# Graph layer with weighted edges, then a routed two-expert feed-forward

A Trainium2 kernel in raw Bass, and a series of changes to it. Each change is traced through the code, then its result is given.

The kernel walks 16 groups of 512 rows, each in 32 steps, with `adj` streamed by SP into the 8-slot `chunk` ring. DVE masks and squares a chunk and ACT takes its logarithm and inverse between them; PE transposes it into one of three `tp` tiles, ACT's `weigh` turns that into a `wT` slot, and PE's `products` accumulates `msg` times `wT` into `acc`. After a group's last product DVE's `gate_sum` copies `acc` to `accT`, and `gate_slot` calls on PE, ACT and DVE carry out normalisation and routing during the next group, or after the loop for the last one. Routed rows then pass through the expert units and are combined. Counting semaphores order the engines against each other; `weighted` and `added` start with a preset of `WSLOTS`, so their waits express how far one engine may run ahead of the other.

## The inputs

The reference program's inputs, by name, type and shape:

~~~text
x: float32 [8192, 128]
adj: float32 [8192, 8192]
L0_gnn_W: float32 [128, 128]
L0_gnn_B: float32 [128]
L0_ffn_gate_w: float32 [128, 16]
L0_ffn_gate_b: float32 [16]
L0_ffn_w1: float32 [16, 128, 256]
L0_ffn_b1: float32 [16, 256]
L0_ffn_w2: float32 [16, 256, 128]
L0_ffn_b2: float32 [16, 128]
L0_ffn_gamma: float32 [128]
L0_ffn_beta: float32 [128]
~~~

## The kernel

This version passes the check below. Parts that the changes do not touch are left out, as marked.

~~~python
import math
import concourse.bass as bass
from concourse import mybir
from contextlib import ExitStack
F32 = mybir.dt.float32
I32 = mybir.dt.int32
U32 = mybir.dt.uint32
ALU = mybir.AluOpType
ACT = mybir.ActivationFunctionType
AX = mybir.AxisListType
P = 128
EPS = 1e-5
TINY = 1e-18
PEAK = math.exp(-2.0)
def gnn_moe_kernel(nc, x, adj, gnn_w, gnn_b, gate_w, gate_b, w1, b1, w2, b2, gamma, beta, out):
    N, D = x.shape
    E, _, F = w1.shape
    FT = F // P
    K = 2
    TB = 4
    ROWS = TB * P
    GROUPS = N // ROWS
    JC = 512
    CHUNKS = N // JC
    RING = 8
    PAIRS = JC // (2 * P)
    PPG = CHUNKS * PAIRS
    STEPS = GROUPS * PPG
    WSLOTS = 3
    TSLOTS = 3
    X_PARTS = RING // 2
    BEHIND = 2
    PARTS_OF = GROUPS // X_PARTS
    SQUARE_LEAD, LOG_LEAD, MASK_LEAD = 2, 4, 6
    assert PAIRS == 2 and CHUNKS % RING == 0 and RING % 2 == 0
    BATCHES = (8, 6, 2)
    TILES = (2, 2, 1)
    UR = [t * P for t in TILES]
    UW = max(UR)
    FIRST = [sum(BATCHES[:b]) for b in range(len(BATCHES) + 1)]
    assert FIRST[-1] == GROUPS
    REGION = [n * ROWS + u for n, u in zip(BATCHES, UR)]
    BASE = [sum(E * r + u for r, u in zip(REGION[:b], UR)) for b in range(len(BATCHES) + 1)]
    UNITS = [K * n * ROWS // u + E for n, u in zip(BATCHES, UR)]
    UNIT0 = [sum(UNITS[:b]) for b in range(len(BATCHES) + 1)]
    NU = UNIT0[-1]
    MOST = max(UNITS)
    KB = K * TB
    W1, W2, B2, B1 = 0, F, F + FT * D, F + FT * D + D
    BLOB = B1 + FT
    adj_v = adj.rearrange("(g b p) j -> p g b j", b=TB, p=P)
    out_v = out.rearrange("(g b p) d -> p g b d", b=TB, p=P)
    x_v = x.rearrange("(t p) d -> p t d", p=P)
    rows_in = nc.dram_tensor("rows_in", [BASE[-1], D], F32).ap()
    rows_out = [nc.dram_tensor(f"rows_out{b}", [n * UR[b], D], F32).ap() for b, n in enumerate(UNITS)]
    y_kept = nc.dram_tensor("y_kept", [GROUPS, P, TB * D], F32).ap()
    ctx = ExitStack()
    with ctx:
        def sb(name, shape, dt=F32):
            return ctx.enter_context(nc.sbuf_tensor(name, shape, dt))
        def sem(name):
            return ctx.enter_context(nc.semaphore(name))
        chunk = sb("chunk", [P, RING, TB, JC])
        wT = sb("wT", [P, WSLOTS, 2 * ROWS])
        msg = sb("msg", [P, N // P, D])
        xs = sb("xs", [P, N // P, D])
        blobs = sb("blobs", [P, E, BLOB])
        gws = sb("gws", [P, E])
        wgs = sb("wgs", [P, D])
        bg_bc = sb("bg_bc", [P, D])
        gb_bc = sb("gb_bc", [P, E])
        gamma_bc = sb("gamma_bc", [P, D])
        beta_bc = sb("beta_bc", [P, D])
        ident = sb("ident", [P, P])
        ones = sb("ones", [P, P])
        before = sb("before", [P, P])
        eps = sb("eps", [P, 1])
        zeros = sb("zeros", [P, UW // P * D])
# ... lines 79 to 84 left out
        y = sb("y", [P, TB, D])
        yT = sb("yT", [P, ROWS])
        accT = yT
        stats = sb("stats", [P, TB, 6])
# ... lines 89 to 121 left out
        SLOTS, RIN, RT, HT, RO, BACK, ZS, FIN = 4, 8, 3, 3, 4, 4, 3, 2
        ring = chunk[:, :, :, :].rearrange("p r b j -> p (r b j)")
        def carve(start, n, width):
            return [ring[:, start + i * width:start + (i + 1) * width] for i in range(n)]
        slots = carve(0, SLOTS, BLOB)
        RIN_AT = SLOTS * BLOB
        RT_AT = RIN_AT + RIN * UW
        HT_AT = RT_AT + RT * UW
        RO_AT = HT_AT + HT * FT * UW
        HALF = RING // 2 * TB * JC
# ... lines 132 to 136 left out
        back = [t.rearrange("p (k d) -> p k d", k=KB) for t in carve(HALF, BACK, KB * D)]
        zs = [t.rearrange("p (b d) -> p b d", b=TB) for t in carve(HALF + BACK * KB * D, ZS, ROWS)]
        fin = [t.rearrange("p (b d) -> p b d", b=TB) for t in carve(HALF + BACK * KB * D + ZS * ROWS, FIN, ROWS)]
        tp = [ctx.enter_context(nc.psum_tensor(f"tp{i}", [P, 2 * ROWS], F32)) for i in range(TSLOTS)]
        acc = ctx.enter_context(nc.psum_tensor("acc", [P, ROWS], F32))
        misc = ctx.enter_context(nc.psum_tensor("misc", [P, ROWS], F32))
        T_BANK, H_BANK, O_BANK = [tp[(STEPS - i) % TSLOTS] for i in (3, 2, 1)]
        t_bank = [T_BANK[:, i * ROWS:i * ROWS + UW] for i in range(2)]
        h_bank = [H_BANK[:, i * ROWS:i * ROWS + FT * UW] for i in range(2)]
        o_bank = [O_BANK[:, i * ROWS:i * ROWS + UW] for i in range(2)]
        loaded = [sem(f"chunk_loaded{i}") for i in range(RING)]
        weights_in = sem("weights_in")
# ... lines 149 to 157 left out
        turned = sem("turned")
        weighted = sem("weighted")
        added = sem("added")
        accT_out = sem("accT_out")
# ... lines 162 to 200 left out
        AT_ONCE = 16
        W_DMAS = 8 + FT
        POOL_CONSTS = 7 + len(BATCHES)
        CONSTS = POOL_CONSTS + 1
        MISC = 4
        SETUP_MISC = 2
        def batch_at(i):
            return max(b for b in range(len(BATCHES)) if UNIT0[b] <= i)
        GATE_PACE = 1
        TABLE_AT, PADS_AT = 28, 47
        TAIL_TABLES = len(BATCHES) - 1
        COMBINE_WAIT, COMBINE_PACE, COMBINE_LONG = 8, 6, 10
        starts = []
        for b, n in enumerate(BATCHES):
            for _ in range(n):
                at = UNIT0[b + 1] + COMBINE_WAIT
                pace = COMBINE_PACE if starts and UR[batch_at(starts[-1])] > P else COMBINE_LONG
                starts.append(max(at, starts[-1] + pace) if starts else at)
        LAST = starts[-1] + COMBINE_LONG + 2
        def batch_of(u):
            return max(b for b in range(len(BATCHES)) if UNIT0[b] <= u)
        def row(t):
            return t.rearrange("(a d) -> a d", a=1).partition_broadcast(P)
        def rows(t, g):
            return t[:, g * TB:(g + 1) * TB, :] if len(t.shape) == 3 else t[:, g * TB:(g + 1) * TB]
        @block.sync
        def _(sp):
            def load(g, c):
                sp.dma_start(chunk[:, c % RING, :, :],
                             adj_v[:, g, :, c * JC:(c + 1) * JC]).then_inc(loaded[c % RING], 16)
# ... lines 231 to 251 left out
            def store_y(g):
                sp.wait_ge(ln_ready, g + 1)
                sp.dma_start(y_kept[g, :, :], y[:, :, :].rearrange("p b d -> p (b d)")).then_inc(y_stored, 16)
            region_ends, unit_rows = {}, {}
            def pad(b, e):
                if e == 0:
                    sp.wait_ge(ends_ready, b + 1)
                    sp.wait_ge(zeros_ok, 2)
                    _, values = nc.values_load_multi_w_load_instructions(
                        ends[0:1, b, :], engines=[mybir.EngineType.SP], min_val=0, max_val=BASE[-1] - UW,
                        skip_runtime_bounds_check_because="a region's start plus the rows counted in it")
                    region_ends.update(zip(range(E), values))
                sp.dma_start(rows_in[bass.ds(region_ends[e], UR[b]), :].rearrange("(p t) d -> p (t d)", t=TILES[b]),
                             zeros[:, 0:UR[b]]).then_inc(padded, 16)
            for g in range(GROUPS):
                for c in range(CHUNKS):
                    if g == GROUPS - 1 and c + RING >= CHUNKS:
                        break
                    sp.wait_ge(turned, (g * CHUNKS + c + 1) * PAIRS)
                    n = c + RING
                    load(g + n // CHUNKS, n % CHUNKS)
                    if c == 6 and g:
                        store_y(g - 1)
                    for b in range(TAIL_TABLES):
                        if g == FIRST[b + 1] + 1 and c < E // 2:
                            pad(b, 2 * c)
                            pad(b, 2 * c + 1)
# ... lines 279 to 296 left out
            def store_rows(u):
                b = batch_of(u)
                sp.wait_ge(ro_ready, u + 1)
                at = (u - UNIT0[b]) * UR[b]
                sp.dma_start(rows_out[b][at:at + UR[b], :].rearrange("(p t) d -> p (t d)", t=TILES[b]),
                             ro[u % RO][:, 0:UR[b]]).then_inc(ro_out[u % RO], 16)
            def load_z(g):
                if g == 0:
                    sp.wait_ge(y_stored, (GROUPS - 1) * 16)
                if g == GROUPS - 1:
                    sp.wait_ge(y_stored, GROUPS * 16)
                if g >= ZS:
                    sp.wait_ge(fin_ready, g - ZS + 1)
                sp.dma_start(zs[g % ZS].rearrange("p b d -> p (b d)"), y_kept[g, :, :]).then_inc(z_in[g % ZS], 16)
            def store_out(g):
                sp.wait_ge(fin_ready, g + 1)
                sp.dma_start(out_v[:, g, :, :], fin[g % FIN]).then_inc(stored[g % FIN], 16)
            sp.wait_ge(turned, (GROUPS - 1) * PPG + PPG - RING // 2 * PAIRS)
            for u in range(RIN):
                load_rows(u)
# ... lines 317 to 334 left out
        def _(pool):
            pool.memset(ident[:, :], 0.0).then_inc(blank, 1)
            pool.memset(before[:, :], 1.0).then_inc(blank, 1)
            pool.memset(ones[:, :], 1.0).then_inc(const_ok, 1)
            pool.memset(eps[:, :], EPS).then_inc(const_ok, 1)
            pool.wait_ge(blank, 2)
            pool.affine_select(out=ident[:, :], in_=ident[:, :], compare_op=ALU.not_equal, fill=1.0,
                               base=0, pattern=[[-1, P]], channel_multiplier=1).then_inc(const_ok, 1)
            pool.affine_select(out=before[:, :], in_=before[:, :], compare_op=ALU.is_gt, fill=0.0,
                               base=0, pattern=[[1, P]], channel_multiplier=-1).then_inc(const_ok, 1)
            pool.memset(zeros[:, :], 0.0).then_inc(zeros_ok, 1)
            pool.memset(pool_carrier[:, :], 0.0).then_inc(zeros_ok, 1)
            pool.iota(iota_e[:, :], pattern=[[1, E]], base=0, channel_multiplier=0,
                      allow_small_or_imprecise_dtypes=True).then_inc(const_ok, 1)
            for b in range(len(BATCHES)):
                pool.iota(region0[:, b, :], pattern=[[REGION[b], E]], base=BASE[b], channel_multiplier=0,
                          allow_small_or_imprecise_dtypes=True).then_inc(const_ok, 1)
            pool.iota(unit_steps[:, :], pattern=[[P, max(BATCHES) * TB]], base=0, channel_multiplier=0,
                      allow_small_or_imprecise_dtypes=True).then_inc(const_ok, 1)
            pool.iota(unit_no[:, :], pattern=[[1, MOST]], base=0, channel_multiplier=0,
                      allow_small_or_imprecise_dtypes=True).then_inc(const_ok, 1)
            pool.wait_ge(zeros_ok, 2)
            for b in range(len(BATCHES)):
                pool.dma_start(rows_in[BASE[b + 1] - UR[b]:BASE[b + 1], :].rearrange("(p t) d -> p (t d)", t=TILES[b]),
                               zeros[:, 0:UR[b]]).then_inc(spare_zero, 16)
            def carry():
                pool.tensor_tensor(pool_carrier[0:1, 0:1], pool_carrier[0:1, 1:2], pool_carrier[0:1, 2:3],
                                   ALU.mult).then_inc(carried, 1)
            for g in range(GROUPS):
                if g:
                    pool.wait_ge(carried, g)
                pool.wait_ge(rows_ready, g + 1)
                carry()
                for k in range(K):
                    for b in range(TB):
                        pool.indirect_dma_start(
                            rows_in, bass.IndirectOffsetOnAxis(row_now[:, k, b:b + 1].bitcast(U32), 0),
                            y[:, b, :], None).then_inc(scattered, 16)
            def results_there(b):
                for i in range(RO):
                    pool.wait_ge(ro_out[i], UNIT0[b + 1] // RO * 16)
            for b, n in enumerate(BATCHES):
                for g in range(FIRST[b], FIRST[b + 1]):
                    pool.wait_ge(carried, GROUPS + g)
                    if g == FIRST[b]:
                        results_there(b)
                        pool.wait_ge(idx_ready, b + 1)
                    if g >= BACK:
                        pool.wait_ge(back_free, g - BACK + 1)
                    carry()
                    for kb in range(KB):
                        pool.indirect_dma_start(
                            back[g % BACK][:, kb, :], None, rows_out[b],
                            bass.IndirectOffsetOnAxis(row_back[:, g, kb:kb + 1].bitcast(U32), 0)).then_inc(back_in[g % BACK], 16)
        @block.scalar
        def _(act):
            act.preload_act_table_set("natural_log_exp_and_others")
            act.sem_inc(weighted, WSLOTS)
            act.wait_ge(const_ok, CONSTS)
            def slot(c):
                return chunk[:, c % RING, :, :]
            def log(g, c):
                act.wait_ge(masked, g * CHUNKS + c + 1)
                act.activation(slot(c), slot(c), ACT.Ln, bias=TINY).then_inc(logged, 1)
            def invert(g, c):
                act.wait_ge(logged, g * CHUNKS + c + 1)
                act.activation(slot(c), slot(c), ACT.Exp, scale=-1.0).then_inc(inverted, 1)
            def weigh(g, m):
                act.wait_ge(turned, g * PPG + m + 1)
                act.wait_ge(added, g * PPG + m + 1)
                act.activation(wT[:, (g * PPG + m) % WSLOTS, :], tp[(g * PPG + m) % TSLOTS][:, :], ACT.Exp, scale=-2.0).then_inc(weighted, 1)
            def guess(j, i):
                act.wait_ge(mv_ready, j + 1)
                act.activation(lnv[:, :], mv_now[:, i, :, 1], ACT.Ln, bias=eps[:, 0:1]).then_inc(lnv_ready, 1)
                act.wait_ge(lnv_ready, j + 1)
                act.activation(rs[:, i, :], lnv[:, :], ACT.Exp, scale=-0.5).then_inc(guessed, 1)
            def gate_slot(g, m):
                if m == 4:
                    guess(GROUPS + g, 0)
                if m == 16:
                    act.wait_ge(diff_ready, g + 1)
                    act.activation(ed[:, :], dv[:, :], ACT.Exp).then_inc(exp_ready, 1)
            def keep_turned(j):
                act.wait_ge(misc_full, j * SETUP_MISC + 1)
                act.activation(yT[:, :], misc[:, :], ACT.Copy).then_inc(misc_read, 1)
            for c in range(2):
                log(0, c)
                invert(0, c)
            for j in range(2):
                guess(j, 0)
            keep_turned(0)
            for c in range(2, LOG_LEAD):
                log(0, c)
                invert(0, c)
            for g in range(GROUPS):
                for m in range(PPG):
                    c, k = divmod(m, PAIRS)
                    weigh(g, m)
                    if g == 0 and k == 1 and c + 1 < GROUPS:
                        keep_turned(c + 1)
                    turn, i = divmod(m, 2 * PAIRS)
                    n = 2 * turn + i % 2 + LOG_LEAD
                    if not (g == GROUPS - 1 and n >= CHUNKS):
                        (log if i < 2 else invert)(g + n // CHUNKS, n % CHUNKS)
                    if g:
                        gate_slot(g - 1, m - BEHIND)
                    elif k == 0 and c + 2 < GROUPS:
                        guess(c + 2, 0)
            def copy_rows(u):
                act.wait_ge(rin_turned, u + 1)
                if u >= RT:
                    act.wait_ge(hid_full, u - RT + 1)
                n = UR[batch_of(u)]
                act.activation(rT[u % RT][:, 0:n], t_bank[u % 2][:, 0:n], ACT.Copy).then_inc(rT_ready, 1)
            def relu_hidden(u):
                act.wait_ge(hid_full, u + 1)
                if u >= HT:
                    act.wait_ge(o_full, u - HT + 1)
                n = UR[batch_of(u)]
                for t in range(FT):
                    ins = act.activation(hT[u % HT][:, t * n:(t + 1) * n], h_bank[u % 2][:, t * n:(t + 1) * n],
                                         ACT.Relu, bias=slots[u % SLOTS][:, B1 + t:B1 + t + 1])
                ins.then_inc(hT_ready, 1)
            def combine_slot(g, m):
                i = g % 2
                if m == 4:
                    guess(2 * GROUPS + g, i)
                if m == 7:
                    act.wait_ge(rs_ready, g + 1)
                    for b in range(TB):
                        ins = act.activation(zs[g % ZS][:, b, :], zs[g % ZS][:, b, :], ACT.Identity,
                                             bias=shift[:, i, b:b + 1], scale=rs[:, i, b:b + 1])
                    ins.then_inc(zn_ready, 1)
            copy_rows(0)
            copy_rows(1)
            relu_hidden(0)
            for i in range(LAST):
                if i + 2 < NU:
                    copy_rows(i + 2)
                if i + 1 < NU:
                    relu_hidden(i + 1)
                if i % GATE_PACE == 0:
                    gate_slot(GROUPS - 1, i // GATE_PACE)
                for g in range(GROUPS):
                    combine_slot(g, i - starts[g])
        @block.vector
        def _(dve):
            steps = [0]
            def done(ins):
                steps[0] += 1
                ins.then_inc(vec, 1)
            def need():
                dve.wait_ge(vec, steps[0])
            def link(ins):
                done(ins)
                need()
            def slot(c):
                return chunk[:, c % RING, :, :]
            def mask(g, c):
                dve.wait_ge(loaded[c % RING], (g * (CHUNKS // RING) + c // RING + 1) * 16)
                dve.scalar_tensor_tensor(out=slot(c), in0=slot(c), scalar=1.0, in1=slot(c),
                                         op0=ALU.is_lt, op1=ALU.mult).then_inc(masked, 1)
            def square(g, c):
                dve.wait_ge(inverted, g * CHUNKS + c + 1)
                dve.scalar_tensor_tensor(out=slot(c), in0=slot(c), scalar=2.0, in1=slot(c),
                                         op0=ALU.subtract, op1=ALU.mult).then_inc(squared, 1)
            def row_stats(src):
                for b in range(TB):
                    ins = dve.bn_stats(stats[:, b, :], src[:, b, :])
                done(ins)
            def row_moments(i):
                need()
                for b in range(TB):
                    ins = dve.bn_aggr(mv_now[:, i, b, :], stats[:, b, :])
                ins.then_inc(mv_ready, 1)
            def refine(j, i, to):
                dve.wait_ge(guessed, j + 1)
                link(dve.scalar_tensor_tensor(out=nt[:, :], in0=mv_now[:, i, :, 1], scalar=EPS, in1=rs[:, i, :],
                                              op0=ALU.add, op1=ALU.mult))
                link(dve.tensor_tensor(nt[:, :], nt[:, :], rs[:, i, :], ALU.mult))
                link(dve.tensor_scalar(nt[:, :], nt[:, :], -0.5, 1.5, ALU.mult, ALU.add))
                done(dve.tensor_tensor(to, rs[:, i, :], nt[:, :], ALU.mult))
            dve.sem_inc(misc_read, 1)
            dve.wait_ge(x_in, 2 * 16)
            dve.tensor_scalar(wgs[:, :], wgs[:, :], PEAK, None, ALU.mult).then_inc(scaled, 1)
# ... lines 520 to 528 left out
            def norm_stats(j):
                dve.wait_ge(x_part[j // PARTS_OF], 16)
                row_stats(rows(xs, j))
                row_moments(0)
            def norm_rows(j):
                refine(j, 0, rows(rstd, j))
            def keep_messages(j):
                dve.wait_ge(misc_full, j * SETUP_MISC + 2)
                need()
                for b in range(TB):
                    ins = dve.scalar_tensor_tensor(out=rows(msg, j)[:, b, :], in0=misc[:, b * D:(b + 1) * D],
                                                   scalar=rows(rstd, j)[:, b:b + 1], in1=bg_bc[:, :],
                                                   op0=ALU.mult, op1=ALU.add)
                ins.then_inc(misc_read, 1)
            def message_slot(m):
                c, k = divmod(m, PAIRS)
                if k == 0 and c + 2 < GROUPS:
                    norm_stats(c + 2)
                if k == 1 and c + 2 < GROUPS:
                    norm_rows(c + 2)
                if k == 1 and c + 1 < GROUPS:
                    keep_messages(c + 1)
            norm_stats(0)
# ... lines 552 to 557 left out
            for c in range(SQUARE_LEAD):
                square(0, c)
            def gate_sum(g):
                dve.wait_ge(added, (g + 1) * PPG + WSLOTS)
                dve.tensor_copy(accT[:, :], acc[:, :]).then_inc(accT_out, 1)
            def gate_slot(g, m):
                results = SETUP_MISC * GROUPS + g * MISC
                if m == 2:
# ... lines 566 to 643 left out
            def table_slot(b, m):
                n, most = BATCHES[b], BATCHES[b] * ROWS // UR[b]
                first = region0[:, b, :]
                if m == 0:
# ... lines 648 to 680 left out
                    need()
                    done(dve.reduce_sum(u_e, many, AX.X))
                if m == 7:
                    need()
                    done(dve.tensor_tensor(many, many, units_of[0:1, :].unsqueeze(1).to_broadcast([1, UNITS[b], E]), ALU.mult))
                if m == 8:
                    need()
                    done(dve.reduce_sum(u_s, many, AX.X))
                if m == 9:
                    need()
                    dve.tensor_scalar(e_tab[:, now], u_e, float(E - 1), None, ALU.min).then_inc(table_ready, 1)
                    done(dve.tensor_tensor(u_s, unit_no[:, 0:UNITS[b]], u_s, ALU.subtract))
                if m == 10:
                    need()
                    done(dve.tensor_scalar(u_e, u_e, float(REGION[b]), float(BASE[b]), ALU.mult, ALU.add))
                if m == 11:
                    need()
                    done(dve.scalar_tensor_tensor(out=u_s, in0=u_s, scalar=float(UR[b]), in1=u_e, op0=ALU.mult, op1=ALU.add))
                if m == 12:
                    need()
                    dve.tensor_scalar(r_tab[:, now], u_s, float(BASE[b + 1] - UR[b]), None, ALU.min).then_inc(table_ready, 1)
                    done(dve.tensor_scalar(moves[:, :], units_of[:, :], float(UR[b]), -float(REGION[b]), ALU.mult, ALU.add))
                wide = [P, n * KB, E - 1]
                moved = work[:, 0:n * KB * (E - 1)].rearrange("p (r e) -> p r e", e=E - 1)
                flat = row_all[:, FIRST[b]:FIRST[b + 1], :].rearrange("p g k -> p (g k)")
                if m == 13:
                    need()
                    done(dve.tensor_tensor(moved, flat.unsqueeze(2).to_broadcast(wide),
                                           first[:, 1:E].unsqueeze(1).to_broadcast(wide), ALU.is_ge))
                if m == 14:
                    need()
                    done(dve.tensor_tensor(moved, moved, moves[:, 0:E - 1].unsqueeze(1).to_broadcast(wide), ALU.mult))
                if m == 15:
                    need()
                    done(dve.reduce_sum(move[:, 0:n * KB], moved, AX.X))
                if m == 16:
                    need()
                    dve.scalar_tensor_tensor(out=row_back[:, FIRST[b]:FIRST[b + 1], :].rearrange("p g k -> p (g k)"),
                                             in0=flat, scalar=-float(BASE[b]), in1=move[:, 0:n * KB],
                                             op0=ALU.add, op1=ALU.add).then_inc(idx_ready, 1)
            for g in range(GROUPS):
                if g == 1:
                    dve.wait_ge(weights_in, W_DMAS * 16)
                    dve.tensor_tensor(upto_e[:, :, :], iota_e[:, :].unsqueeze(2).to_broadcast([P, E, E]),
                                      iota_e[:, :].unsqueeze(1).to_broadcast([P, E, E]), ALU.is_ge)
                    done(dve.tensor_copy(nexts[:, :], region0[:, 0, :]))
                for m in range(PPG):
                    if g and m == BEHIND:
                        gate_sum(g - 1)
                    turn, k = divmod(m, 2 * PAIRS)
                    n = 2 * turn + k // 2 + (MASK_LEAD if k % 2 == 0 else SQUARE_LEAD)
                    if not (g == GROUPS - 1 and n >= CHUNKS):
                        (mask if k % 2 == 0 else square)(g + n // CHUNKS, n % CHUNKS)
                    if g == 0:
                        message_slot(m)
                    else:
                        gate_slot(g - 1, m - BEHIND)
                    for b in range(TAIL_TABLES):
                        if g == FIRST[b + 1] + 1:
                            table_slot(b, m)
            experts = {}
            def fetch(u):
                b = batch_of(u)
                if u == UNIT0[b]:
                    dve.wait_ge(table_ready, 2 * b + 2)
                if u == UNIT0[b] or u % AT_ONCE == 0:
                    upper = min(u // AT_ONCE * AT_ONCE + AT_ONCE, UNIT0[b + 1])
                    _, values = nc.values_load_multi_w_load_instructions(
                        e_tab[0:1, u:upper], engines=[mybir.EngineType.DVE], min_val=0, max_val=E - 1,
                        skip_runtime_bounds_check_because="a count of experts, clamped to the last one")
                    experts.update(zip(range(u, upper), values))
                if u >= SLOTS:
                    dve.wait_ge(ro_ready, u - SLOTS + 1)
                dve.tensor_copy(slots[u % SLOTS], blobs[:, bass.ds(experts[u], 1), :].rearrange("p a f -> p (a f)")).then_inc(slot_full, 1)
            def add_bias(u):
                dve.wait_ge(o_full, u + 1)
                if u >= RO:
                    dve.wait_ge(ro_out[u % RO], u // RO * 16)
                n, t = UR[batch_of(u)], TILES[batch_of(u)]
                dve.tensor_tensor(ro[u % RO][:, 0:n].rearrange("p (t d) -> p t d", t=t),
                                  o_bank[u % 2][:, 0:n].rearrange("p (t d) -> p t d", t=t),
                                  slots[u % SLOTS][:, B2:B2 + D].unsqueeze(1).to_broadcast([P, t, D]),
                                  ALU.add).then_inc(ro_ready, 1)
            def combine_slot(g, m):
                i, z = g % 2, zs[g % ZS]
                if m == 0:
                    dve.wait_ge(z_in[g % ZS], (g // ZS + 1) * 16)
                    dve.wait_ge(back_in[g % BACK], (g // BACK + 1) * KB * 16)
                if m in (0, 1):
                    if m == 1:
                        need()
                    for b in range(TB):
                        ins = dve.scalar_tensor_tensor(out=z[:, b, :], in0=back[g % BACK][:, m * TB + b, :],
                                                       scalar=rows(share, g)[:, b, m:m + 1], in1=z[:, b, :],
                                                       op0=ALU.mult, op1=ALU.add)
                    done(ins)
                if m == 2:
                    need()
                    dve.sem_inc(back_free, 1)
                    row_stats(z)
                if m == 3:
                    row_moments(i)
                if m == 5:
# ... lines 784 to 791 left out
                if m == 9:
# ... lines 793 to 795 left out
                    dve.tensor_tensor(fin[g % FIN], z, rows(xs, g), ALU.add).then_inc(fin_ready, 1)
            dve.wait_ge(turned, (GROUPS - 1) * PPG + PPG - RING // 2 * PAIRS)
            for u in range(2):
                fetch(u)
            gate_sum(GROUPS - 1)
            for i in range(LAST):
                if 1 <= i <= NU:
# ... lines 803 to 805 left out
                if i % GATE_PACE == 0:
                    gate_slot(GROUPS - 1, i // GATE_PACE)
                table_slot(len(BATCHES) - 1, i - TABLE_AT)
                for g in range(GROUPS):
                    combine_slot(g, i - starts[g])
        @block.tensor
        def _(pe):
            pe.sem_inc(added, WSLOTS)
            pe.wait_ge(const_ok, CONSTS)
            pe.wait_ge(scaled, 1)
            pe.matmul(misc[:, 0:D], ones[:, :], wgs[:, :], start=True, stop=True).then_inc(mean_full, 1)
            def turn_rows(src):
                for b in range(TB):
                    ins = pe.transpose(misc[:, b * P:(b + 1) * P], src[:, b, :], ident[:, :])
                ins.then_inc(misc_full, 1)
            def message_turn(j):
                pe.wait_ge(misc_read, 1 + j * SETUP_MISC)
                pe.wait_ge(x_part[j // PARTS_OF], 16)
                turn_rows(rows(xs, j))
            def message_products(j):
                pe.wait_ge(misc_read, 1 + j * SETUP_MISC + 1)
                for b in range(TB):
                    ins = pe.matmul(misc[:, b * D:(b + 1) * D], yT[:, b * P:(b + 1) * P], wgs[:, :],
                                    start=True, stop=True)
                ins.then_inc(misc_full, 1)
            pe.wait_ge(centred, 1)
            message_turn(0)
            message_products(0)
            def gate_slot(g, m):
                results = 1 + SETUP_MISC * GROUPS + g * MISC
                if m == 1:
                    pe.wait_ge(accT_out, g + 1)
                    pe.wait_ge(misc_read, results)
                    for b in range(TB):
                        ins = pe.transpose(misc[:, b * P:(b + 1) * P], accT[:, b * P:(b + 1) * P], ident[:, :])
                    ins.then_inc(misc_full, 1)
                if m == 7:
                    pe.wait_ge(ln_ready, g + 1)
                    turn_rows(y)
                if m == 10:
                    pe.wait_ge(misc_read, results + 2)
                    for b in range(TB):
                        ins = pe.matmul(misc[:, b * E:(b + 1) * E], yT[:, b * P:(b + 1) * P], gws[:, :],
                                        start=True, stop=True)
                    ins.then_inc(misc_full, 1)
                if m == 17:
                    pe.wait_ge(hot_ready, g + 1)
                    flat = both[:, :, :].rearrange("p b e -> p (b e)")
                    pe.matmul(misc[:, 0:TB * E], before[:, :], flat, start=True, stop=False, skip_group_check=True)
                    for d in range(1, TB):
                        pe.matmul(misc[:, d * E:TB * E], ones[:, :], flat[:, 0:(TB - d) * E], start=False,
                                  stop=(d == TB - 1), skip_group_check=True)
                    for b in range(TB):
                        ins = pe.matmul(misc[:, TB * E:(TB + 1) * E], ones[:, :], flat[:, b * E:(b + 1) * E],
                                        start=(b == 0), stop=(b == TB - 1), skip_group_check=True)
                    ins.then_inc(misc_full, 1)
            def products(g, m):
                pe.wait_ge(weighted, WSLOTS + g * PPG + m + 1)
                if g and m == 0:
                    pe.wait_ge(accT_out, g)
                if g == 0 and m % PAIRS == 0:
                    pe.wait_ge(misc_read, 1 + (m // PAIRS + 1) * SETUP_MISC)
                for k in range(2):
                    n = 2 * m + k
                    ins = pe.matmul(acc[:, :], msg[:, n, :], wT[:, (g * PPG + m) % WSLOTS, k * ROWS:(k + 1) * ROWS],
                                    start=(n == 0), stop=(n == 2 * PPG - 1))
                ins.then_inc(added, 1)
            for g in range(GROUPS):
                if g == 1:
                    pe.wait_ge(weights_in, W_DMAS * 16)
                for m in range(PPG):
                    c, k = divmod(m, PAIRS)
                    s = g * PPG + m
                    if k == 0:
                        pe.wait_ge(squared, g * CHUNKS + c + 1)
                    if s >= TSLOTS:
                        pe.wait_ge(weighted, WSLOTS + s + 1 - TSLOTS)
                    for t in range(2):
                        for b in range(TB):
                            j = (2 * k + t) * P
                            ins = pe.transpose(tp[s % TSLOTS][:, t * ROWS + b * P:t * ROWS + (b + 1) * P],
                                               chunk[:, c % RING, b, j:j + P], ident[:, :])
                    ins.then_inc(turned, 1)
                    if s >= BEHIND:
                        products(*divmod(s - BEHIND, PPG))
                    if g == 0 and c + 1 < GROUPS:
                        (message_turn if k == 0 else message_products)(c + 1)
                    if g:
                        gate_slot(g - 1, m - BEHIND)
            for m in range(PPG - BEHIND, PPG):
                products(GROUPS - 1, m)
            def turn_tile(u):
                pe.wait_ge(rin_full[u % RIN], (u // RIN + 1) * 16)
                if u >= 2:
                    pe.wait_ge(rT_ready, u - 1)
                for t in range(TILES[batch_of(u)]):
                    ins = pe.transpose(t_bank[u % 2][:, t * P:(t + 1) * P], rin[u % RIN][:, t * D:(t + 1) * D], ident[:, :])
                ins.then_inc(rin_turned, 1)
            def hidden(u):
                pe.wait_ge(slot_full, u + 1)
                pe.wait_ge(rT_ready, u + 1)
                if u >= 2:
                    pe.wait_ge(hT_ready, u - 1)
                n = UR[batch_of(u)]
                for t in range(FT):
                    ins = pe.matmul(h_bank[u % 2][:, t * n:(t + 1) * n],
                                    slots[u % SLOTS][:, W1 + t * P:W1 + (t + 1) * P], rT[u % RT][:, 0:n],
                                    start=True, stop=True)
                ins.then_inc(hid_full, 1)
            def output(u):
                pe.wait_ge(hT_ready, u + 1)
                if u >= 2:
                    pe.wait_ge(ro_ready, u - 1)
                n = UR[batch_of(u)]
                for r in range(0, n, P):
                    for t in range(FT):
                        ins = pe.matmul(o_bank[u % 2][:, r:r + D], hT[u % HT][:, t * n + r:t * n + r + P],
                                        slots[u % SLOTS][:, W2 + t * D:W2 + (t + 1) * D],
                                        start=(t == 0), stop=(t == FT - 1))
                ins.then_inc(o_full, 1)
            turn_tile(0)
            turn_tile(1)
            hidden(0)
            for i in range(NU):
                if i + 2 < NU:
                    turn_tile(i + 2)
                if i + 1 < NU:
                    hidden(i + 1)
                output(i)
                if i % GATE_PACE == 0:
                    gate_slot(GROUPS - 1, i // GATE_PACE)
_INS = ['x', 'adj', 'L0_gnn_W', 'L0_gnn_B', 'L0_ffn_gate_w', 'L0_ffn_gate_b', 'L0_ffn_w1', 'L0_ffn_b1',
        'L0_ffn_w2', 'L0_ffn_b2', 'L0_ffn_gamma', 'L0_ffn_beta']
_OUTS = [((8192, 128), 'float32')]
def kernel(**inputs):
    import numpy as _np
    import concourse.bacc as _bacc
# ... lines 943 to 946 left out
    for name in _INS:
        a = _np.ascontiguousarray(inputs[name])
        arrays[f"in_{name}_dram"] = a
        args.append(nc.dram_tensor(f"in_{name}_dram", a.shape, _mybir.dt.from_np(a.dtype), kind="ExternalInput").ap())
    for i, (shape, dtype) in enumerate(_OUTS):
        dt = _mybir.dt.from_np(_np.dtype(dtype))
        args.append(nc.dram_tensor(f"out_{i}_dram", shape, dt, kind="ExternalOutput").ap())
# ... lines 954 to 958 left out
~~~

## The check

Each version is built for the chip and then run in the instruction-level simulator with its race detector on. The run must end, and the outputs must be finite and agree with the reference within bounds. A version can fail by a data race (a PSUM bank conflict among them), a semaphore race, a deadlock, NaN or inf, wrong values, a read of memory that it has not written, or a refusal by the build. The simulator fills memory that was never written with NaN and refuses most reads of bytes that still belong to an earlier tile.

## Change 1, to the kernel above

~~~diff
--- before.py
+++ after.py
@@ -867,7 +867,7 @@
                     pe.wait_ge(misc_read, 1 + (m // PAIRS + 1) * SETUP_MISC)
                 for k in range(2):
                     n = 2 * m + k
-                    ins = pe.matmul(acc[:, :], msg[:, n, :], wT[:, (g * PPG + m) % WSLOTS, k * ROWS:(k + 1) * ROWS],
+                    ins = pe.matmul(acc[:, :], msg[:, n, :], wT[:, m % WSLOTS, k * ROWS:(k + 1) * ROWS],
                                     start=(n == 0), stop=(n == 2 * PPG - 1))
                 ins.then_inc(added, 1)
             for g in range(GROUPS):
~~~

The change makes `products` pick its `wT` slot by `m % WSLOTS`, while `weigh` still picks by `(g * PPG + m) % WSLOTS`. Two things are to be checked: whether the `weighted` and `added` waits protect the slot that `products` reads until its matmuls finish, and whether that slot is the one `weigh` filled for the same step in every group.

Let s be `g * PPG + m`. `products` waits for `weighted` at WSLOTS + s + 1, and the preset is 3, so weighs 0 to s have ended. `weigh` of step s waits for `added` at s + 1, which, less the preset of 3, means products 0 to s - 3 have ended. Both counts protect slot s % 3: step s fills it, and step s - 3 was its previous reader.

PPG is 32, and 32 % 3 = 2. In group 0 the two index expressions agree. At g = 1, m = 0, step 32, `weigh` fills slot 2 while `products` reads slot 0. Slot 0 belongs to steps 30 and 33. The `weigh` of step 33 needs `turned` at 34 and `added` at 34, so it may start once product 30 has ended. Of the weighs, the matmul of step 32 has waited for those through 32, and its wait for `accT_out` at 1 rests on product 31, so on weigh 31. Nothing orders its read of `wT` slot 0 against the write of step 33, in either direction: a data race. The read also names another step's weights, a second fault, but the unordered pair is met at that very read, before any output is compared.

Verdict: it fails with a data race.

Result: the version failed with a data race.

~~~text
RaceCondition: Single-core race (core 0)
READ(wT) without proper synchronization with prior op WRITE(wT) which is Activation instruction #123, but this READ is only synchronized with Activation instructions through #121.
Prior Instruction I-3410 : ACT Activation wait:S[added]>=34 out=[dt.float32@wT_set:[[3072, 128], [1, 1024]]] in=[dt.float32@tp0_set:[[1024, 128], [1, 1024]], 0, -2, 0] func=ActivationFunctionType.Exp  update:S[weighted]++1
Current Instruction I-12318 :  PE Matmult wait:S[accT_out]>=1 out=[dt.float32@acc_set:[[512, 128], [1, 512]]] in=[dt.float32@wT_set:[[3072, 128], [1, 512]], dt.float32@msg_set:[[8192, 128], [1, 128]]] start_tensor_calc=True stop_tensor_calc=False tile_size=(128, 128) tile_position=(0, 0) 
~~~

## Change 2, to the kernel above

~~~diff
--- before.py
+++ after.py
@@ -886,8 +886,8 @@
                             ins = pe.transpose(tp[s % TSLOTS][:, t * ROWS + b * P:t * ROWS + (b + 1) * P],
                                                chunk[:, c % RING, b, j:j + P], ident[:, :])
                     ins.then_inc(turned, 1)
-                    if s >= BEHIND:
-                        products(*divmod(s - BEHIND, PPG))
+                    if m:
+                        products(g, m - 1)
                     if g == 0 and c + 1 < GROUPS:
                         (message_turn if k == 0 else message_products)(c + 1)
                     if g:
~~~

The change makes the tensor loop call `products(g, m - 1)` whenever `m` is nonzero, in place of the call two steps behind, and leaves the closing loop over `PPG - BEHIND` as it is. Two things are to be checked: whether each `wT` slot is filled when `products` reads it one step behind, and whether every step's `products` runs exactly once, so that `added` reaches the count `gate_sum` awaits.

At PE step s the new call handles step s - 1 and waits for `weighted` at 3 + s. With the preset of 3 that means weighs 0 to s - 1, so the slot is filled. That `weigh` needs `turned` at s, raised by transposes PE issued one step earlier. The fill order holds.

Within one group m runs from 1 to 31, so `products` covers steps 0 to 30. Step 31 has no call at m = 0 of the next group; the closing loop serves only group 15, where it would also repeat step 30. After group 0, `added` stands at 3 + 31 = 34. At step 2 of group 1 DVE enters `gate_sum(0)` and waits for 1 × 32 + 3 = 35. At step 1 of group 1 PE enters `products(1, 0)` and waits for `accT_out` at 1, which only `gate_sum(0)` raises. PE, stopped there, has raised `turned` to 34, so `weigh(1, 2)`, waiting for 35, stops ACT, and SP stops waiting for 36. DVE needs an increment PE will never issue, and PE needs DVE: a deadlock. The repeated step 30 lies far beyond this point.

Verdict: it deadlocks.

Result: the version deadlocked.

~~~text
DeadlockException: Deadlock detected!
simulate(): machine quiescent with 26 timeline(s) still parked — deadlock:
  core 0 I-111: parked on SemWait { wait: SyncWait { sync_type: semaphore, id: 121, ant_name: Some("turned"), wait_mode: sem_ge_imm, wait_value: Some(36), wait_reg: None }, receive_overhead_ns: 0 }
  core 0 I-12305: parked on DeviceAcquire { device: Engine { engine: PE, component: WAIT_STAGE }, role: OTHER, parts: DeviceParts { mask: 65535, mode: 0 } }
  core 0 I-12305: parked on SemWait { wait: SyncWait { sync_type: semaphore, id: 124, ant_name: Some("accT_out"), wait_mode: sem_ge_imm, wait_value: Some(1), wait_reg: None }, receive_overhead_ns: 29 }
  core 0 I-12306: parked on DeviceAcquire { device: Engine { engine: PE, component: WAIT_STAGE }, role: OTHER, parts: DeviceParts { mask: 65535, mode: 0 } }
[cut]
~~~

## Change 3, to the kernel above

~~~diff
--- before.py
+++ after.py
@@ -724,9 +724,9 @@
                     dve.tensor_tensor(upto_e[:, :, :], iota_e[:, :].unsqueeze(2).to_broadcast([P, E, E]),
                                       iota_e[:, :].unsqueeze(1).to_broadcast([P, E, E]), ALU.is_ge)
                     done(dve.tensor_copy(nexts[:, :], region0[:, 0, :]))
+                if g:
+                    gate_sum(g - 1)
                 for m in range(PPG):
-                    if g and m == BEHIND:
-                        gate_sum(g - 1)
                     turn, k = divmod(m, 2 * PAIRS)
                     n = 2 * turn + k // 2 + (MASK_LEAD if k % 2 == 0 else SQUARE_LEAD)
                     if not (g == GROUPS - 1 and n >= CHUNKS):
~~~

The change moves DVE's call of `gate_sum(g - 1)` from step `BEHIND` of group `g` to before that group's first step. Two things are to be checked: whether PE and ACT can finish the previous group's last `products` without a `mask` or `square` that DVE issues after `gate_sum`, and whether all earlier reads of `accT`, which shares memory with `yT`, are over when it is written.

When DVE reaches `gate_sum(g - 1)` it has issued squares through n = 17, chunk (g, 1), and masks through n = 21, chunk (g, 5). The call has moved ahead of `mask(g, 6)` and `square(g, 2)`. PE issues the last two products of group g - 1 at steps 0 and 1 of group g, whose transposes need `squared` only at 16g + 1. ACT's last log before `weigh(g - 1, 31)` is for (g, 3), inside the masks issued. DVE's `gate_slot(g - 2, ...)` calls all lie in group g - 1. `square(g, 2)` is first needed by the transposes of step 4 and `mask(g, 6)` by ACT's step 4, so `added` reaches 32g + 3 without them.

The memory of `accT` and `yT` is read by PE: in `message_products` before and during group 0, and in `gate_slot` at m = 1 and m = 10, which are steps 3 and 12 of group g - 1. All precede `products(g - 1, 31)` on PE, and by the TensorE page of the Trainium skill matmuls complete in program order. The awaited `added` count includes that last product, so these reads have ended before `tensor_copy` writes `accT`.

Verdict: it passes the check.

Result: the version passed the check.
